# A change to a kernel

A Trainium2 kernel in raw Bass. Each change is traced through the code before it is run; then its result is given, and at the end why.

## The inputs

From the reference program:

~~~python
kernel_name = 'mk_metaformer_d4_conv_nhwc256_r2_9624d7'
~~~

The reference program's inputs, by name, type and shape:

~~~text
x: float32 [8, 32, 32, 128]
L0_conv_w1: float32 [128, 16]
L0_conv_b1: float32 [16]
L0_conv_w2: float32 [16, 128]
L0_conv_b2: float32 [128]
L0_conv_gamma: float32 [128]
L0_conv_beta: float32 [128]
L0_conv_moving_mean: float32 [128]
L0_conv_moving_var: float32 [128]
L0_ffn_gate_w: float32 [128, 8]
L0_ffn_gate_b: float32 [8]
L0_ffn_w1: float32 [8, 128, 512]
L0_ffn_b1: float32 [8, 512]
L0_ffn_w2: float32 [8, 512, 128]
L0_ffn_b2: float32 [8, 128]
L1_conv_W1: float32 [128, 32]
L1_conv_b1: float32 [32]
L1_conv_W2: float32 [32, 72]
L1_conv_b2: float32 [72]
L1_ffn_Wg: float32 [128, 8]
L1_ffn_bg: float32 [8]
L1_ffn_W1: float32 [8, 128, 512]
L1_ffn_b1: float32 [8, 512]
L1_ffn_W2: float32 [8, 512, 128]
L1_ffn_b2: float32 [8, 128]
L2_conv_base_weight: float32 [128, 128]
L2_conv_spline_weight: float32 [128, 128, 9]
L2_conv_spline_scaler: float32 [128, 128]
L2_conv_bn_base_gamma: float32 [128]
L2_conv_bn_base_beta: float32 [128]
L2_conv_bn_base_mean: float32 [128]
L2_conv_bn_base_var: float32 [128]
L2_conv_bn_spline_gamma: float32 [128]
L2_conv_bn_spline_beta: float32 [128]
L2_conv_bn_spline_mean: float32 [128]
L2_conv_bn_spline_var: float32 [128]
L2_ffn_gate_w: float32 [128, 8]
L2_ffn_gate_b: float32 [8]
L2_ffn_W1: float32 [8, 128, 256]
L2_ffn_b1: float32 [8, 256]
L2_ffn_W2: float32 [8, 256, 128]
L2_ffn_b2: float32 [8, 128]
L3_conv_W: float32 [128, 128]
L3_ffn_gate_w: float32 [128, 16]
L3_ffn_gate_b: float32 [16]
L3_ffn_w1: float32 [16, 128, 256]
L3_ffn_w2: float32 [16, 128, 256]
L3_ffn_w3: float32 [16, 256, 128]
~~~

## The kernel

This version passes the check below. Parts that the changes do not touch are left out, as marked.

~~~python
from contextlib import ExitStack
import numpy as np
import concourse.bass as bass
from concourse import mybir
ALU = mybir.AluOpType
ACT = mybir.ActivationFunctionType
AX = mybir.AxisListType
F32 = mybir.dt.float32
BF16 = mybir.dt.bfloat16
I32 = mybir.dt.int32
P = 128
C = 128
B, HH, WW = 8, 32, 32
IMG = HH * WW
N = B * IMG
NT = N // P
TPB = IMG // P
# ... lines 18 to 29 left out
class Sem:
    def __init__(self, handle):
        self.h = handle
        self.base = 0
class Chain:
    def __init__(self, eng, sem, before):
        self.eng, self.sem, self.before, self.n = eng, sem, before, 0
    def note(self, ins):
        self.n += 1
        ins.then_inc(self.sem.h, 1)
    def settle(self):
        self.eng.wait_ge(self.sem.h, self.before + self.n)
    def link(self, ins):
        self.note(ins)
        self.settle()
# ... lines 45 to 66 left out
class Core:
    def __init__(self, nc, ctx, ins, out):
        self.nc, self.ctx, self.ins, self.out = nc, ctx, ins, out
        self.sems = {}
        def sb(name, shape, dt=F32):
            return ctx.enter_context(nc.sbuf_tensor(name, shape, dt))
        self.sb = sb
        self.x = sb("residual", [P, NT, C])
        self.ch = sb("channel_major", [P, B * 34 * 34])
        self.rows0 = sb("rows_first_choice", [P, NT, ROW])
        self.rows1 = sb("rows_second_choice", [P, NT, ROW])
        self.wts = sb("expert_weights", [P, 12288])
        self.ps = ctx.enter_context(nc.psum_tensor("psum", [P, 8, BANK], F32))
        self.xn = self.flat(self.rows0)[:, 0:N].rearrange("p (t c) -> p t c", c=C)
        self.mixed = self.flat(self.rows1)[:, 0:N]
        self.ident = sb("identity", [P, P])
        self.tri = sb("upper_triangle", [P, P], BF16)
        self.ones = sb("ones_square", [P, P], BF16)
        self.rank = sb("expert_rank", [P, EMAX])
        self.region = sb("region_start", [P, EMAX])
        self.partition = sb("partition_index", [P, 1])
        self.tile_no = sb("tile_number", [P, 144])
        self.token_id = sb("token_id", [P, NT, 2], I32)
        self.token_id1 = sb("token_id_one_choice", [P, NT], I32)
        self.pad_rows = sb("pad_rows", [P, ROW])
        self.zeros = sb("zeros", [P, C])
        self.eps = sb("epsilons", [P, 4])
        self.eps3, self.eps5, self.eps6, self.eps7 = (self.eps[:, j:j + 1] for j in range(4))
        self.stats = sb("bn_stats", [P, NT, 6])
        self.mean = sb("mean", [P, NT])
        self.var4 = sb("four_variances", [P, NT])
        self.rstd = sb("rstd", [P, NT])
        self.counts = sb("expert_counts", [P, EMAX])
        self.tile_expert = sb("tile_expert", [1, 144], I32)
        self.tile_row = sb("tile_row", [1, 144], I32)
        self.dispatched = nc.dram_tensor("dispatched", (EMAX * REGION + P, ROW), F32, kind="Internal").ap()
        self.returned = nc.dram_tensor("returned", (N * 2, C), F32, kind="Internal").ap()
# ... lines 104 to 106 left out
    def sem(self, name):
        if name not in self.sems:
            self.sems[name] = Sem(self.ctx.enter_context(self.nc.semaphore(name)))
        return self.sems[name]
    def advance(self, **counts):
        for name, n in counts.items():
            self.sems[name].base += n
def constants(k):
# ... lines 115 to 119 left out
    with ExitStack() as ctx, nc.Block() as block:
# ... lines 121 to 134 left out
        def _(dve):
            dve.memset(k.ident[:], 0.0).then_inc(s_set.h, 1)
# ... lines 137 to 162 left out
    k.advance(const_set=5, const_made=8, x_loaded=16 * (B + 2))
STAT_OPS = 6
def finish_stats(dve, k, ch, tiles=slice(0, NT)):
# ... lines 166 to 174 left out
    ch.link(dve.scalar_tensor_tensor(out=var4, in0=spare, scalar=4.0 / C, in1=var4, op0=ALU.mult, op1=ALU.add))
def norm_mixer(k, layer):
# ... lines 177 to 185 left out
    def when(name, n):
        return s[name].h, s[name].base + n
    with ExitStack() as ctx, nc.Block() as block:
# ... lines 189 to 206 left out
        def _(dve):
            if layer == 0:
                dve.memset(k.ch[:], 0.0).then_inc(s["border_cleared"].h, 1)
            for b in range(B):
                ch = Chain(dve, s["norm_step"], s["norm_step"].base + b * per)
                tiles = slice(b * TPB, (b + 1) * TPB)
# ... lines 213 to 234 left out
        def _(pe):
            for b in range(B):
# ... lines 237 to 240 left out
                for t in range(TPB):
                    bank, at = 2 * (b % 2) + t // 4, (t % 4) * P
# ... lines 243 to 245 left out
        def _(act):
            act.wait_ge(*when("norm_step", B * per + STAT_OPS))
            act.activation(k.rstd[:], k.var4[:], ACT.Sqrt, bias=k.eps6, scale=0.25).then_inc(s["root_ready"].h, 1)
# ... lines 249 to 251 left out
            def normalise(b):
                for t in range(b * TPB + 3, (b + 1) * TPB, 4):
                    ins = act.activation(k.xn[:, t, :], k.x[:, t, :], ACT.Identity, scale=k.rstd[:, t:t + 1],
                                         bias=k.var4[:, t:t + 1])
# ... lines 256 to 269 left out
    k.advance(norm_step=B * per + STAT_OPS, root_ready=1, rstd_ready=2, norm_most=B, norm_rest=B, turned=B,
# ... lines 271 to 273 left out
    if choices == 2:
        k.advance(choices_added=B)
    if layer == 0:
        k.advance(border_cleared=1)
def ffn_inputs(k, layer):
    i = k.ins
    if layer == 0:
        return i["L0_ffn_gate_w"], i["L0_ffn_gate_b"], i["L0_ffn_w1"], i["L0_ffn_b1"], i["L0_ffn_w2"], i["L0_ffn_b2"]
    if layer == 1:
        return i["L1_ffn_Wg"], i["L1_ffn_bg"], i["L1_ffn_W1"], i["L1_ffn_b1"], i["L1_ffn_W2"], i["L1_ffn_b2"]
    if layer == 2:
        return i["L2_ffn_gate_w"], i["L2_ffn_gate_b"], i["L2_ffn_W1"], i["L2_ffn_b1"], i["L2_ffn_W2"], i["L2_ffn_b2"]
    return i["L3_ffn_gate_w"], i["L3_ffn_gate_b"], i["L3_ffn_w1"], i["L3_ffn_w2"], i["L3_ffn_w3"], None
ROUTE_STATS = 1 + TPB + STAT_OPS
FIRST_IMAGES = [6, 6, 4, 6]
# ... lines 289 to 306 stand in the diff
        self.s = {n: k.sem(n) for n in names}
        taken = 0
        def sb(name, shape, dt=F32):
            nonlocal taken
            size = int(np.prod(shape[1:]))
            if room is None or dt == BF16 or taken + size > room.shape[1]:
                return ctx.enter_context(nc.sbuf_tensor(f"{name}_{layer}", shape, dt))[:]
            view = room[:, taken:taken + size]
# ... lines 315 to 340 left out
        self.ntf = sb("tiles", [P, E])
# ... lines 342 to 353 left out
    def when(self, name, n):
        return self.s[name].h, self.s[name].base + n
# ... lines 356 to 359 left out
    def load_gate(self, sp):
        gate_w, gate_b = ffn_inputs(self.k, self.layer)[:2]
# ... lines 362 to 364 left out
    def load_weights(self, sp):
        for dst, src in expert_weight_loads(self.k, self.layer):
# ... lines 367 to 373 left out
        for j, table in enumerate((k.tile_expert, k.tile_row)):
            sp.dma_start(table[0:1, lo:hi], self.plani[0:hi - lo, part, j:j + 1]).then_inc(self.s["table_loaded"].h, 16)
        sp.wait_ge(*self.when("table_loaded", 32 * (part + 1)))
# ... lines 377 to 382 stand in the diff
            pe.wait_ge(*self.when("place_step", (b - 1) * self.place_ops + 2))
        mixed = self.mixed(b)
        for t in range(TPB):
            bank, at = (self.BANK_A, self.BANK_B)[t // 4], (t % 4) * P
            ins = pe.transpose(self.k.ps[:, bank, at:at + P], mixed[:, t * P:(t + 1) * P], self.k.ident[:])
        ins.then_inc(self.s["mix_turned"].h, 1)
    def turn_rows(self, pe, b):
        pe.wait_ge(*self.when("rows_ready", b + 1))
        for t in range(TPB):
            bank, at = (self.BANK_A, self.BANK_B)[t // 4], (t % 4) * P
            ins = pe.transpose(self.k.ps[:, bank, at:at + P], self.k.rows0[:, b * TPB + t, 0:C], self.k.ident[:])
        ins.then_inc(self.s["rows_turned"].h, 1)
    def gate(self, pe, b):
# ... lines 396 to 398 left out
        pe.wait_ge(*self.when("rows_kept", b + 1))
        for t in range(TPB):
            ins = pe.matmul(self.k.ps[:, self.BANK_B, t * E:(t + 1) * E], self.turned[:, t * P:(t + 1) * P], self.gw[:],
# ... lines 402 to 415 left out
        ch = Chain(dve, self.s["route_reset"], self.s["route_reset"].base)
# ... lines 417 to 429 left out
    def half_added(self, b, h):
        return self.when("add_step", b * self.stat_ops + 1 + h * (1 + TPB // 2))
    def add_half(self, dve, b, h):
        k = self.k
        ch = Chain(dve, self.s["add_step"], self.s["add_step"].base + b * self.stat_ops + h * (1 + TPB // 2))
        dve.wait_ge(*self.mixed_ready(b, h))
        tiles = slice(b * TPB + h * TPB // 2, b * TPB + (h + 1) * TPB // 2)
        xs = k.x[:, tiles, :].rearrange("p t c -> p (t c)")
        ch.link(dve.tensor_tensor(xs, xs, self.halves(h), ALU.add))
        for t in range(tiles.start, tiles.stop):
            ch.note(dve.bn_stats(k.stats[:, t, :], k.x[:, t, :]))
        return ch
    def add(self, dve, b):
        if self.halves:
            ch = self.add_half(dve, b, 1)
            ch.settle()
            finish_stats(dve, self.k, ch, slice(b * TPB, (b + 1) * TPB))
# ... lines 447 to 461 stand in the diff
        dve.reciprocal(k.rstd[:, tiles], k.rstd[:, tiles]).then_inc(self.s["route_rstd"].h, 1)
        dve.wait_ge(*self.when("route_rstd", b + 1))
        for t in range(b * TPB, (b + 1) * TPB):
            ins = dve.tensor_scalar(k.rows0[:, t, 0:C], k.x[:, t, :], k.mean[:, t:t + 1], k.rstd[:, t:t + 1],
                                    ALU.subtract, ALU.mult)
        ins.then_inc(self.s["rows_ready"].h, 1)
        self.address(dve, b)
    def invert(self, dve, b):
        k, tiles = self.k, slice(b * TPB, (b + 1) * TPB)
        dve.wait_ge(*self.when("route_root", b + 1))
        dve.reciprocal(k.rstd[:, tiles], k.rstd[:, tiles]).then_inc(self.s["route_rstd"].h, 1)
        dve.wait_ge(*self.when("route_rstd", 2 * b + 1))
        dve.scalar_tensor_tensor(out=k.var4[:, tiles], in0=k.mean[:, tiles], scalar=-1.0, in1=k.rstd[:, tiles],
                                 op0=ALU.mult, op1=ALU.mult).then_inc(self.s["route_rstd"].h, 1)
        self.address(dve, b)
    def address(self, dve, b):
        k, tiles = self.k, slice(b * TPB, (b + 1) * TPB)
        for c in range(self.K):
            src = k.token_id1[:, tiles] if self.K == 1 else k.token_id[:, tiles, c]
            dve.tensor_copy(self.rows[c][:].bitcast(I32)[:, tiles, C], src)
    def choose(self, dve, b):
        k, E, K = self.k, self.E, self.K
        lg, lg2, oh, top, ex, msk = self.lg, self.lg2, self.oh, self.top, self.ex, self.msk
        ch = Chain(dve, self.s["choose_step"], self.s["choose_step"].base + b * self.choose_ops)
# ... lines 486 to 508 left out
    def place(self, dve, b):
        k, E, K, f = self.k, self.E, self.K, self.f
        oh, pos, tmp, exo, wsum = self.oh, self.pos, self.tmp, self.exo, self.wsum
        tiles = slice(b * TPB, (b + 1) * TPB)
        ch = Chain(dve, self.s["place_step"], self.s["place_step"].base + b * self.place_ops)
# ... lines 514 to 536 left out
        dve.tensor_copy(k.rows0[:, tiles, C + 1], w0).then_inc(self.s["slots_ready"].h, 1)
        if K == 2:
            dve.tensor_tensor(k.rows1[:, tiles, C + 1], w0, exo[:, :, E], ALU.mult).then_inc(self.s["slots_ready"].h, 1)
# ... lines 540 to 546 left out
        ch.note(dve.scalar_tensor_tensor(out=self.seg_tmp[:, 0, 0:n], in0=here, scalar=mine, in1=self.seg_step[:, 0:n],
                                         op0=ALU.is_le, op1=ALU.mult, accum_out=tile))
        ch.link(dve.scalar_tensor_tensor(out=self.seg_tmp[:, 1, 0:n], in0=here, scalar=mine, in1=jumps,
                                         op0=ALU.is_le, op1=ALU.mult, accum_out=row))
# ... lines 551 to 553 left out
    def plan_first(self, dve):
        k, E = self.k, self.E
        whole = self.seg_len[:, 0:E]
        ch = Chain(dve, self.s["plan_step"], self.s["plan_step"].base)
        dve.wait_ge(*self.when("place_step", self.first_images * self.place_ops))
# ... lines 559 to 565 left out
    def plan_second(self, dve):
        k, E, n = self.k, self.E, 2 * self.E
        whole, start, jump = self.seg_len[:, 0:E], self.seg_start, self.seg_jump
        ch = Chain(dve, self.s["plan_step"], self.s["plan_step"].base + self.plan_ops)
        dve.wait_ge(*self.when("place_step", B * self.place_ops))
# ... lines 571 to 577 left out
        ch.note(dve.tensor_tensor(self.seg_len[:, E:n], self.ntf[:], whole, ALU.subtract))
        ch.link(dve.scalar_tensor_tensor(out=start[:, E:n], in0=whole, scalar=float(P), in1=start[:, 0:E], op0=ALU.mult,
                                         op1=ALU.add))
        ch.note(dve.tensor_tensor_scan(self.seg_end[:], self.seg_ones[:], self.seg_len[:], 0.0, ALU.mult, ALU.add))
        ch.link(dve.tensor_tensor(jump[:], start[:, 1:n + 1], start[:, 0:n], ALU.subtract))
        ch.link(dve.scalar_tensor_tensor(out=jump[:], in0=self.seg_len[:], scalar=float(-P), in1=jump[:], op0=ALU.mult,
# ... lines 584 to 589 stand in the diff
        act.activation(k.rstd[:, tiles], k.var4[:, tiles], ACT.Sqrt, bias=k.eps5,
                       scale=0.25).then_inc(self.s["route_root"].h, 1)
    def normalise(self, act, b):
        k = self.k
        act.wait_ge(*self.when("route_rstd", 2 * b + 2))
        for t in range(b * TPB, (b + 1) * TPB):
            ins = act.activation(k.rows0[:, t, 0:C], k.x[:, t, :], ACT.Identity, scale=k.rstd[:, t:t + 1],
                                 bias=k.var4[:, t:t + 1])
        ins.then_inc(self.s["rows_ready"].h, 1)
    def keep_rows(self, act, b):
        k, tiles = self.k, slice(b * TPB, (b + 1) * TPB)
        act.wait_ge(*self.when("rows_turned", b + 1))
        if b:
            act.wait_ge(*self.when("logits_ready", b))
        act.activation(self.turned[:], k.ps[:, self.BANK_A:self.BANK_B + 1, :].rearrange("p a n -> p (a n)"),
                       ACT.Copy).then_inc(self.s["rows_kept"].h, 1)
        if self.K == 2:
            act.activation(k.rows1[:, tiles, 0:C], k.rows0[:, tiles, 0:C], ACT.Copy).then_inc(self.s["rows_copied"].h, 1)
# ... lines 608 to 618 left out
    def slots_known(self, pool, b):
        K = self.K
# ... lines 621 to 639 left out
    def scalar_between(self, act, b, n, after):
        for step, part in zip(after, (self.root, self.keep_rows, self.exp)):
            if b and n == step:
# ... lines 643 to 649 stand in the diff
                       place_step=B * self.place_ops, slots_ready=K * B, rows_sent=16 * NT * K, pads_ready=1, pads_sent=16 * E,
                       plan_step=self.plan_ops, route_reset=self.reset_ops, plan_ready=2, table_loaded=64)
def expert_weight_loads(k, layer):
    f = FFN[layer]
    E, F = f["E"], f["F"]
    _, _, w1, b1, w2, b2 = ffn_inputs(k, layer)
    first, second = expert_weight_views(k, layer)
# ... lines 657 to 663 left out
def expert_weight_views(k, layer):
    f = FFN[layer]
# ... lines 666 to 677 left out
class Experts:
    PSX, PSH, PSY = 0, 2, 4
    HB = 4
    def __init__(self, k, layer, ctx, route):
        nc, f = k.nc, FFN[layer]
        self.k, self.layer, self.f, self.route, self.tail = k, layer, f, route, TAILS[layer]
        self.E, self.K, self.F = E, K, F = f["E"], f["K"], f["F"]
        self.T = N * K // P + E
        self.J = J = F // P
        self.gated, self.guard = f["gated"], f["guard"]
        self.wide = wide = 2 * F if f["gated"] else F
        self.b1, self.b2 = (None, None) if f["gated"] else (ffn_inputs(k, layer)[3], ffn_inputs(k, layer)[5])
        self.first, self.second = expert_weight_views(k, layer)
        self.vector_copies = not f["gated"] and not f["guard"]
        self.split = (route.first_tiles - 1) // RING
        names = ("x_turned", "x_copied", "w_copied", "hidden_ready", "act_ready", "gated_ready", "y_ready", "y_read", "y_guarded",
                 "guard_step", "bias_columns", "bias_rows", "bias_weighted")
        self.s = {n: k.sem(n) for n in names}
        self.s_row = [k.sem(f"slot_rows{r}") for r in range(RING)]
        self.s_out = [k.sem(f"results_sent{r}") for r in range(RING)]
        self.loads = 16 * len(expert_weight_loads(k, layer))
        self.uses = [len(range(r, self.T, RING)) for r in range(RING)]
        taken = {0: 0, 1: 0}
        def room(rows, a, n):
            at = taken[rows]
            taken[rows] += a * n
            assert taken[rows] <= route.first_images * TPB * ROW
            return k.flat((k.rows0, k.rows1)[rows])[:, at:at + a * n].rearrange("p (a n) -> p a n", n=n)
        self.rt, self.ys = room(1, RING, ROW), room(1, RING, C)
        self.xt, self.wc, self.hs = room(0, 2, C), room(0, 2, wide), room(0, self.HB, F)
        self.gs = room(0, self.HB, F) if f["gated"] else self.hs
        if f["guard"]:
            self.gm = room(0, 6, C)
            self.carry = ctx.enter_context(nc.sbuf_tensor("guard_carry", [P, 2], F32))
        if self.b2 is not None:
            self.b2rows, self.wb = room(0, E, C), room(0, 4, C)
            self.bcol = ctx.enter_context(nc.sbuf_tensor(f"bias_columns_{layer}", [P, E * J], F32))
    def when(self, name, n):
        return self.s[name].h, self.s[name].base + n
# ... lines 717 to 723 left out
    def tiles(self, eng, step):
# ... lines 725 to 742 left out
        k, route = self.k, self.route
# ... lines 744 to 777 left out
    def tensor(self, pe):
        k, f, route, s_row = self.k, self.f, self.route, self.s_row
        def turn_rows(t, u):
            pe.wait_ge(s_row[u].h, s_row[u].base + (t - u) * (16 // RING) + 16)
            pe.transpose(k.ps[:, self.PSX + u % 2, 0:P], self.rt[:, u, 0:C], k.ident[:]).then_inc(self.s["x_turned"].h, 1)
# ... lines 783 to 800 left out
        back, rows, gate, rank = self.tail["pe"]
        def step(t, u, last):
            at = t if isinstance(t, int) else -1
# ... lines 804 to 822 left out
    def scalar(self, act):
        k, f, route = self.k, self.f, self.route
        def copy_weights(t, u):
# ... lines 826 to 828 left out
            act.activation(self.wc[:, u % 2, :], self.first[:, bass.ds(e, 1), :].rearrange("p a f -> p (a f)"),
                           ACT.Copy).then_inc(self.s["w_copied"].h, 1)
        def activate(t, u):
# ... lines 832 to 842 left out
            for j in range(self.J):
                cols = slice(j * P, (j + 1) * P)
                ins = act.activation(self.hs[:, u % self.HB, cols], k.ps[:, self.PSH + u % 2, cols], f["act"],
                                     bias=self.bcol[:, bass.ds(e * self.J + j, 1)])
            ins.then_inc(self.s["act_ready"].h, 1)
            act.activation(self.wb[:, u % 4, :], self.b2rows[:, bass.ds(e, 1), :].rearrange("p a c -> p (a c)"), ACT.Copy,
                           scale=self.rt[:, u, C + 1:C + 2]).then_inc(self.s["bias_weighted"].h, 1)
        root, keep, exp = self.tail["act"]
        def step(t, u, last):
            at = t if isinstance(t, int) else -1
            if not last and not self.vector_copies:
                copy_weights(t + 1, (u + 1) % RING)
            if at == root:
                route.root(act, B - 1)
                if route.scalar_norm:
                    route.normalise(act, B - 1)
            if at == keep:
                route.keep_rows(act, B - 1)
# ... lines 861 to 866 stand in the diff
        if self.b2 is not None:
            act.wait_ge(*self.when("bias_columns", 16))
            act.wait_ge(*self.when("bias_rows", 16))
        if not self.vector_copies:
            copy_weights(0, 0)
        self.tiles(act, step)
    def vector(self, dve):
        k, f, route = self.k, self.f, self.route
# ... lines 875 to 890 left out
        def scale(t, u):
# ... lines 892 to 916 left out
        add, norm, choose, place, plan = self.tail["dve"]
        def step(t, u, last):
            at = t if isinstance(t, int) else -1
# ... lines 920 to 951 left out
        k, route, T = self.k, self.route, self.T
# ... lines 953 to 967 left out
    def done(self):
        k, T = self.k, self.T
        k.advance(x_turned=T, x_copied=T, w_copied=0 if self.vector_copies else T, hidden_ready=T, act_ready=T,
                  y_ready=T, y_read=T, weights_loaded=self.loads)
        if self.gated:
            k.advance(gated_ready=T)
        if self.guard:
            k.advance(guard_step=3 * T, y_guarded=T)
        if self.b2 is not None:
            k.advance(bias_columns=16, bias_rows=16, bias_weighted=T)
# ... lines 978 to 981 left out
    for j, v in enumerate(vectors):
        sp.dma_start(dst[:, j:j + 1], v.rearrange("(c a) -> c a", a=1)).then_inc(sem.h, 16)
def mixer_fractal(k):
# ... lines 985 to 991 stand in the diff
    slope_scale = 0.1 / LN2
    norm_scale = slope_scale * float(np.sqrt(5.0) * LN2)
    ch4 = k.ch[:].rearrange("p (b h w) -> p b h w", b=B, h=34)
    inner = ch4[:, :, 1:33, 1:33]
    slope = k.flat(k.rows0).rearrange("p (b n) -> p b n", b=B)[:, :, 0:IMG]
    energy = k.mixed.rearrange("p (b n) -> p b n", b=B)
    with ExitStack() as ctx, nc.Block() as block:
        def sb(name, shape, dt=F32):
            return ctx.enter_context(nc.sbuf_tensor(name, shape, dt))
        w = k.wts[:]
        taken = 0
        def grid(rows, cols):
            nonlocal taken
            at, taken = taken, taken + rows * cols
            return w[:, at:at + rows * cols].rearrange("p (h w) -> p h w", w=cols)
        wide2, s2, wide4, s4, wide8, s8 = (grid(r, c) for r, c in ((34, 33), (33, 37), (37, 35), (35, 43), (43, 39),
                                                                   (40, 40)))
        assert taken <= 9216
        log_store = sb("logs", [P, 4 * IMG + 8 * WW])
        logs = log_store[:, 0:4 * IMG].rearrange("p (a n) -> p a n", a=4)
        wide16 = log_store[:, 3 * IMG:].rearrange("p (h w) -> p h w", w=WW)
        s16 = wide16[:, 0:HH, :]
        minus = sb("minus_identity", [P, P])
# ... lines 1015 to 1022 left out
        inv = sb("range_inverse", [P, B])
        lowest = sb("lowest", [P, B])
        sums = sb("slope_sums", [P, B])
        sq = sb("squeezed", [P, B])
# ... lines 1027 to 1034 stand in the diff
            load_columns(sp, s["mix_loaded"], vec, [i["L0_conv_b2"], i["L0_conv_gamma"], i["L0_conv_beta"],
                                                    i["L0_conv_moving_mean"], i["L0_conv_moving_var"]])
            sp.dma_start(w1[:], i["L0_conv_w1"]).then_inc(s["mix_loaded"].h, 16)
            sp.dma_start(w2[:], i["L0_conv_w2"]).then_inc(s["mix_loaded"].h, 16)
# ... lines 1039 to 1041 left out
            ex.sync_early(sp)
            route.load_gate(sp)
            route.load_weights(sp)
            ex.sync(sp)
        BOX = 9
        PRE = 6
        @block.vector
        def _(dve):
            ch = Chain(dve, s["mix_v"], s["mix_v"].base)
            dve.tensor_scalar(minus[:], k.ident[:], -1.0, None, ALU.mult).then_inc(s["mix_minus"].h, 1)
            ch.note(dve.tensor_reduce(rng[:, 0, :], inner, AX.XY, ALU.max))
            ch.link(dve.tensor_reduce(rng[:, 1, :], inner, AX.XY, ALU.min))
# ... lines 1054 to 1059 left out
            assert ch.n == PRE
            def make_slope(b):
                dve.wait_ge(*when("mix_squares", 5 * b + 3))
                dve.scalar_tensor_tensor(out=slope[:, b, :], in0=contrast[0], scalar=3.0, in1=slope[:, b, :], op0=ALU.mult,
                                         op1=ALU.add, accum_out=sums[:, b:b + 1]).then_inc(s["mix_sim"].h, 1)
            def make_energy(b):
                c2 = Chain(dve, s["mix_energy"], s["mix_energy"].base + b * 3)
                dve.wait_ge(*when("mix_squares", 5 * b + 4))
                c2.link(dve.tensor_tensor(sqr[0], sqr[0], sqr[1], ALU.add))
                c2.link(dve.tensor_tensor(sqr[0], sqr[0], sqr[2], ALU.add))
                dve.wait_ge(*when("mix_squares", 5 * (b + 1)))
                c2.link(dve.tensor_tensor(energy[:, b, :], sqr[0], energy[:, b, :], ALU.mult))
            for b in range(B):
                ch = Chain(dve, s["mix_v"], s["mix_v"].base + PRE + b * BOX)
                if b == 0:
                    dve.wait_ge(*when("mix_zeroed", 1))
# ... lines 1076 to 1101 left out
                assert ch.n == BOX
# ... lines 1103 to 1106 left out
            ch = Chain(dve, s["mix_prep"], s["mix_prep"].base)
            dve.wait_ge(*when("mix_sim", B))
            dve.wait_ge(*when("mix_loaded", 16 * 8))
            ch.link(dve.tensor_scalar(sq[:], sums[:], slope_scale / IMG, None, ALU.mult))
            dve.wait_ge(*when("mix_sq1", 1))
            ch.link(dve.reciprocal(bn[:, 1:2], bn[:, 0:1]))
            ch.link(dve.tensor_tensor(bn[:, 1:2], bn[:, 1:2], vec[:, 1:2], ALU.mult))
            ch.link(dve.tensor_tensor(bn[:, 2:3], bn[:, 1:2], vec[:, 3:4], ALU.mult))
            ch.link(dve.tensor_tensor(bn[:, 2:3], vec[:, 2:3], bn[:, 2:3], ALU.subtract))
# ... lines 1116 to 1145 stand in the diff
            pool.wait_ge(*when("mix_range", 1))
            pool.partition_all_reduce(rngall[:].rearrange("p a b -> p (a b)"), rng[:].rearrange("p a b -> p (a b)"), P,
                                      bass.bass_isa.ReduceOp.max).then_inc(s["mix_allmax"].h, 1)
# ... lines 1149 to 1151 left out
        def _(act):
            views = (s2[:, 1:33, 3:35], s4[:, 2:34, 6:38], s8[:, 4:36, 4:36], s16)
            act.activation(w[:, 0:taken], k.zeros[:, 0:1].to_broadcast([P, taken]), ACT.Copy).then_inc(s["mix_zeroed"].h, 1)
            def log(b, j):
# ... lines 1156 to 1158 left out
                act.activation(logs[:, j, :].rearrange("p (h w) -> p h w", w=WW), views[j], ACT.Ln,
                               bias=k.eps7).then_inc(s["mix_logs"].h, 1)
            def squares(b):
                if b:
                    act.wait_ge(*when("mix_energy", 3 * b))
                for j, scale in ((1, 0.5 ** 0.5), (0, 0.5 ** 0.5), (2, 0.5)):
                    act.wait_ge(*when("mix_contrast", 3 * b + (1, 0, 2).index(j) + 1))
                    act.activation(sqr[j], contrast[j], ACT.Square, scale=scale).then_inc(s["mix_squares"].h, 1)
                    if j == 1:
                        act.activation(slope[:, b, :], contrast[1], ACT.Copy).then_inc(s["mix_squares"].h, 1)
            def square_slope(b):
                act.wait_ge(*when("mix_sim", b + 1))
                act.activation(energy[:, b, :], slope[:, b, :], ACT.Square, scale=norm_scale).then_inc(s["mix_squares"].h, 1)
# ... lines 1172 to 1182 left out
            act.activation(bn[:, 0:1], vec[:, 4:5], ACT.Sqrt, bias=k.eps3).then_inc(s["mix_sq1"].h, 1)
            act.wait_ge(*when("mix_mm", 1))
            act.activation(hid[:], k.ps[0:RED, 0, 0:B], ACT.Relu, bias=b1[:]).then_inc(s["mix_excite"].h, 1)
            act.wait_ge(*when("mix_mm", 2))
            act.activation(exc[:], k.ps[:, 1, 0:B], ACT.Sigmoid, bias=vec[:, 0:1]).then_inc(s["mix_excite"].h, 1)
# ... lines 1188 to 1205 stand in the diff
                if b + 1 < B:
                    gates(b + 1)
                if b:
# ... lines 1209 to 1211 left out
        def _(pe):
            pe.wait_ge(*when("mix_minus", 1))
            plus = k.ident[:]
            terms = {1: ((plus, 2), (minus[:], 1)), 0: ((plus, 3), (minus[:], 0)),
                     2: ((plus, 3), (plus, 0), (minus[:], 2), (minus[:], 1))}
            for b in range(B):
                pe.wait_ge(*when("mix_logs", 4 * b + 3))
                if b:
                    pe.wait_ge(*when("mix_squares", 5 * b))
                    pe.wait_ge(*when("mix_sim", b))
                for n, (j, parts) in enumerate(terms.items()):
                    if n == 1:
                        pe.wait_ge(*when("mix_logs", 4 * b + 4))
                    for half in range(2):
                        for m, (weights, scale) in enumerate(parts):
# ... lines 1227 to 1231 left out
            pe.wait_ge(*when("mix_prep", 1))
            pe.wait_ge(*when("mix_squares", 5 * B))
            pe.matmul(k.ps[0:RED, 0, 0:B], w1[:], sq[:], start=True, stop=True).then_inc(s["mix_mm"].h, 1)
            pe.wait_ge(*when("mix_excite", 1))
            pe.matmul(k.ps[:, 1, 0:B], w2[:], hid[:], start=True, stop=True).then_inc(s["mix_mm"].h, 1)
# ... lines 1237 to 1244 left out
def mixer_involution(k):
# ... lines 1246 to 1256 left out
    def when(name, n):
        return s[name].h, s[name].base + n
    ch4 = k.ch[:].rearrange("p (b h w) -> p b h w", b=B, h=34)
    with ExitStack() as ctx, nc.Block() as block:
        def sb(name, shape, dt=F32):
            return ctx.enter_context(nc.sbuf_tensor(name, shape, dt))
# ... lines 1263 to 1276 left out
        def mixed(b):
            return mixed_first if b == 0 else k.ch[:, (b - 1) * 34 * 34:(b - 1) * 34 * 34 + IMG]
        route = Router(k, 1, ctx, mixed, lambda b: (s["inv_stored"], s["inv_stored"].base + 2 * (b + 1)))
# ... lines 1280 to 1360 left out
        def _(act):
            act.wait_ge(*when("inv_loaded", loads))
            def bias(b, half):
# ... lines 1364 to 1367 left out
                act.activation(hid_a[:, half, :], k.ps[:, 0, :], ACT.Identity, bias=b1[:]).then_inc(s["inv_part"].h, 1)
                act.wait_ge(*when("inv_part", 5 * h + 1))
                act.activation(hid_b[0:RED, half, :], hid_a[0:RED, half, :], ACT.Copy).then_inc(s["inv_part"].h, 1)
                act.wait_ge(*when("inv_rest", 3 * h + 1))
                act.activation(hid_b[RED:2 * RED, half, :], rest[RED:2 * RED, :], ACT.Copy).then_inc(s["inv_part"].h, 1)
                act.activation(hid_a[2 * RED:P, half, :], rest[2 * RED:P, :], ACT.Copy).then_inc(s["inv_part"].h, 1)
                act.activation(hid_b[2 * RED:3 * RED, half, :], rest[2 * RED:3 * RED, :], ACT.Copy).then_inc(s["inv_part"].h, 1)
            def store(b, half):
                act.wait_ge(*when("inv_sum", b * PER + (half + 1) * TAPS))
                act.activation(mixed(b)[:, half * BANK:(half + 1) * BANK], k.ps[:, 4 + half, :],
                               ACT.Copy).then_inc(s["inv_stored"].h, 1)
# ... lines 1379 to 1393 left out
        def _(dve):
# ... lines 1395 to 1416 left out
            def leave(b, half):
# ... lines 1418 to 1421 left out
                dve.scalar_tensor_tensor(out=rest[:], in0=k.ps[:, 0, :], scalar=b1[:], in1=hid_a[:, half, :], op0=ALU.add,
                                         op1=ALU.subtract).then_inc(s["inv_rest"].h, 1)
            def third(b, half):
                dve.wait_ge(*when("inv_part", 5 * (2 * b + half) + 5))
                g1, g3 = slice(RED, 2 * RED), slice(3 * RED, P)
                dve.tensor_tensor(hid_b[g1, half, :], rest[g1, :], hid_b[g1, half, :], ALU.subtract).then_inc(s["inv_rest"].h, 1)
                dve.tensor_tensor(hid_b[g3, half, :], rest[g3, :], hid_a[g3, half, :], ALU.subtract).then_inc(s["inv_rest"].h, 1)
# ... lines 1429 to 1449 left out
def mixer_spline(k):
# ... lines 1451 to 1458 left out
    def when(name, n):
        return s[name].h, s[name].base + n
    with ExitStack() as ctx, nc.Block() as block:
        def sb(name, shape, dt=F32):
            return ctx.enter_context(nc.sbuf_tensor(name, shape, dt))
# ... lines 1464 to 1475 left out
        room = k.wts[:, used:used + 8 * IMG].rearrange("p (a n) -> p a n", n=IMG)
# ... lines 1477 to 1479 left out
        route = Router(k, 2, ctx, lambda b: k.ch[:, b * IMG:(b + 1) * IMG],
                       lambda b: (s["spl_mixed"], s["spl_mixed"].base + b + 1))
# ... lines 1482 to 1501 left out
        def _(dve):
# ... lines 1503 to 1537 left out
            def bends(b):
                if b >= 2:
                    dve.wait_ge(*when("spl_used", b - 1))
                for j in range(BENDS):
                    dve.tensor_scalar(basis(b)[:, j, :], k.ch[:, b * IMG:(b + 1) * IMG], bend[:, j:j + 1], 0.0,
                                      ALU.subtract, ALU.max).then_inc(s["spl_basis"].h, 1)
            def add_base(b):
                dve.wait_ge(*when("spl_used", b + 1))
                dve.wait_ge(*when("spl_silu", b + 1))
                both = k.ps[:, 2 + 2 * (b % 2):4 + 2 * (b % 2), :].rearrange("p a n -> p (a n)")
# ... lines 1548 to 1551 left out
            dve.tensor_tensor(level[:, 1:2], level[:, 0:1], k.ps[:, 0, 0:1], ALU.subtract).then_inc(s["spl_level"].h, 1)
# ... lines 1553 to 1564 left out
        def _(act):
            act.wait_ge(*when("spl_loaded", 16 * 11))
            for j in range(2):
                act.activation(bn[:, j, 0:1], vec[:, 4 * j + 3:4 * j + 4], ACT.Sqrt, bias=k.eps3).then_inc(s["spl_root"].h, 1)
            act.wait_ge(s["spl_v"].h, s["spl_v"].base + k.spline_pre)
            act.wait_ge(*when("spl_wturned", 1))
            for t in range(TERMS):
                act.activation(spt[:, t, :], k.ps[:, 4, t * P:(t + 1) * P], ACT.Identity,
                               scale=rng[:, 2:3]).then_inc(s["spl_wcopied"].h, 1)
            for b in range(B):
# ... lines 1575 to 1579 left out
                act.activation(silu[:, b % 2, :], k.ps[:, 0:2, :].rearrange("p a n -> p (a n)"), ACT.Silu, scale=bn[:, 0, 1:2],
                               bias=bn[:, 0, 2:3]).then_inc(s["spl_silu"].h, 1)
# ... lines 1582 to 1624 left out
def mixer_attention(k):
# ... lines 1626 to 1629 left out
    def when(name, n):
        return s[name].h, s[name].base + n
# ... lines 1632 to 1635 left out
    with ExitStack() as ctx, nc.Block() as block:
        def sb(name, shape, dt=F32):
            return ctx.enter_context(nc.sbuf_tensor(name, shape, dt))
# ... lines 1639 to 1641 left out
        route = Router(k, 3, ctx, None, lambda b, h: when("att_y", b * PER + (h + 1) * KEYS),
                       halves=lambda h: k.ps[:, 4 + h, :])
# ... lines 1644 to 1662 left out
        def _(act):
# ... lines 1664 to 1667 left out
            def root(b):
                v = ssq[:, b * TPB:(b + 1) * TPB]
                act.wait_ge(*when("att_norm", 2 * b + 1))
                act.activation(v, v, ACT.Sqrt).then_inc(s["att_root"].h, 1)
            def values(b, u):
                act.wait_ge(*when("att_value", b + 1))
                act.activation(val[:, b, :], k.ps[:, 4 + 2 * u:6 + 2 * u, :].rearrange("p a n -> p (a n)"),
                               ACT.Copy).then_inc(s["att_vcopied"].h, 1)
                act.wait_ge(*when("att_turned", b + 1))
                act.activation(xft[:, b * IMG:(b + 1) * IMG], k.ps[:, 2 * u:2 * u + 2, :].rearrange("p a n -> p (a n)"),
                               ACT.Copy).then_inc(s["att_copied"].h, 1)
# ... lines 1679 to 1727 left out
        def _(pe):
            pe.wait_ge(*when("att_loaded", 16))
            def values(b, u):
                if past(b, 2):
                    pe.wait_ge(*when("att_copied", b - 1))
                for t in range(TPB):
                    bank, at = 4 + 2 * u + t // 4, (t % 4) * P
# ... lines 1735 to 1738 left out
                for t in range(TPB):
                    bank, at = 2 * u + t // 4, (t % 4) * P
# ... lines 1741 to 1751 left out
            def gather(g):
# ... lines 1753 to 1756 left out
                for t in range(TPB // 2):
                    ins = pe.matmul(k.ps[:, 4 + h, t * P:(t + 1) * P], r2[g % 3][:, t * P:(t + 1) * P],
                                    val[:, b, j * P:(j + 1) * P], start=(j == 0 and t == 0), stop=(j == KEYS - 1),
                                    skip_group_check=True)
# ... lines 1761 to 1771 left out
def finish(k):
# ... lines 1773 to 1776 left out
    with ExitStack() as ctx, nc.Block() as block:
# ... lines 1778 to 1789 left out
        def _(dve):
            for b in range(B):
                dve.wait_ge(s_each[b].h, s_each[b].base + 16)
                xs = k.x[:, b * TPB:(b + 1) * TPB, :]
                for c in range(2):
                    dve.tensor_tensor(xs, xs, buf[b // 4][:, b % 4, :, c * C:(c + 1) * C], ALU.add).then_inc(s_add.h, 1)
# ... lines 1796 to 1801 left out
        for layer in range(4):
# ... lines 1803 to 1820 left out
    arrays, ins = {}, {}
# ... lines 1822 to 1824 left out
        ins[name] = nc.dram_tensor(f"in_{name}", a.shape, F32, kind="ExternalInput").ap()
# ... lines 1826 to 1829 left out
~~~

## The check

Each version is built for the chip and then run in the instruction-level simulator with its race detector on. The run must end, and the outputs must be finite and agree with the reference within bounds. A version can fail by a data race, a semaphore race, a deadlock, NaN or inf, wrong values, a read of memory that it has not written, or a refusal by the build. The simulator fills memory that was never written with NaN and refuses most reads of bytes that still belong to an earlier tile.

## Change 1, to the kernel above

~~~diff
--- before.py
+++ after.py
@@ -289,18 +289,19 @@
 FIRST_TILES = [8 * 6 - 8, 16 * 6 - 16, 16 * 4 - 8, 16 * 6 - 16]
 class Router:
     BANK_A, BANK_B = 6, 7
-    def __init__(self, k, layer, ctx, mixed, mixed_ready, room=None, scalar_norm=False, halves=None):
+    def __init__(self, k, layer, ctx, mixed, mixed_ready, room=None, scalar_norm=False, halves=None, folded=None):
         nc, f = k.nc, FFN[layer]
         self.k, self.nc, self.layer, self.f = k, nc, layer, f
         self.mixed, self.mixed_ready, self.scalar_norm, self.halves = mixed, mixed_ready, scalar_norm, halves
-        self.stat_ops = ROUTE_STATS + (1 if halves else 0)
+        self.folded = folded
+        self.stat_ops = ROUTE_STATS + (1 if halves else -1 if folded else 0)
         self.E, self.K = E, K = f["E"], f["K"]
         self.T = N * K // P + E
         self.first_images, self.first_tiles = FIRST_IMAGES[layer], FIRST_TILES[layer]
         self.G = E + K - 1
         self.choose_ops = 7 if K == 1 else 14
         self.place_ops = 3 + 3 * K + 2 + (4 if f["capacity"] else 0)
-        names = ("mix_turned", "add_step", "route_root", "route_rstd", "rows_ready", "rows_turned", "rows_kept",
+        names = ("mix_turned", "sum_kept", "add_step", "route_root", "route_rstd", "rows_ready", "rows_turned", "rows_kept",
                  "rows_copied", "gate_loaded", "logits_ready", "choose_step", "chosen", "exp_ready", "ranked",
                  "place_step", "slots_ready", "rows_sent", "pads_ready", "pads_sent", "weights_loaded", "plan_step", "route_reset",
                  "plan_ready", "table_loaded")
@@ -377,6 +378,11 @@
     def turn_back(self, pe, b):
         if self.halves:
             return
+        if self.folded:
+            if b:
+                pe.wait_ge(*self.when("place_step", (b - 1) * self.place_ops + 2))
+            self.folded(pe, b).then_inc(self.s["mix_turned"].h, 1)
+            return
         sem, n = self.mixed_ready(b)
         pe.wait_ge(sem.h, n)
         if b:
@@ -447,15 +453,18 @@
             return
         k, tiles = self.k, slice(b * TPB, (b + 1) * TPB)
         ch = Chain(dve, self.s["add_step"], self.s["add_step"].base + b * self.stat_ops)
-        dve.wait_ge(*self.when("mix_turned", b + 1))
-        xs = k.x[:, tiles, :].rearrange("p t c -> p (t c)")
-        both = k.ps[:, self.BANK_A:self.BANK_B + 1, :].rearrange("p a n -> p (a n)")
-        ch.link(dve.tensor_tensor(xs, xs, both, ALU.add))
+        if self.folded:
+            dve.wait_ge(*self.when("sum_kept", b + 1))
+        else:
+            dve.wait_ge(*self.when("mix_turned", b + 1))
+            xs = k.x[:, tiles, :].rearrange("p t c -> p (t c)")
+            both = k.ps[:, self.BANK_A:self.BANK_B + 1, :].rearrange("p a n -> p (a n)")
+            ch.link(dve.tensor_tensor(xs, xs, both, ALU.add))
         for t in range(b * TPB, (b + 1) * TPB):
             ch.note(dve.bn_stats(k.stats[:, t, :], k.x[:, t, :]))
         ch.settle()
         finish_stats(dve, k, ch, tiles)
-        assert ch.n == ROUTE_STATS
+        assert ch.n == self.stat_ops
     def norm(self, dve, b):
         k, tiles = self.k, slice(b * TPB, (b + 1) * TPB)
         dve.wait_ge(*self.when("route_root", b + 1))
@@ -584,6 +593,12 @@
                                          op1=ALU.add))
         self.columns(ch, dve, 1, n)
         self.plan_ops += ch.n
+    def keep_sum(self, act, b):
+        k, tiles = self.k, slice(b * TPB, (b + 1) * TPB)
+        act.wait_ge(*self.when("mix_turned", b + 1))
+        act.activation(k.x[:, tiles, :].rearrange("p t c -> p (t c)"),
+                       k.ps[:, self.BANK_A:self.BANK_B + 1, :].rearrange("p a n -> p (a n)"),
+                       ACT.Copy).then_inc(self.s["sum_kept"].h, 1)
     def root(self, act, b):
         k, tiles = self.k, slice(b * TPB, (b + 1) * TPB)
         act.wait_ge(*self.when("add_step", (b + 1) * self.stat_ops))
@@ -643,7 +658,7 @@
                 part(act, b - 1)
     def done(self):
         E, K = self.E, self.K
-        self.k.advance(mix_turned=0 if self.halves else B, add_step=B * self.stat_ops, route_root=B,
+        self.k.advance(mix_turned=0 if self.halves else B, sum_kept=B if self.folded else 0, add_step=B * self.stat_ops, route_root=B,
                        route_rstd=2 * B if self.scalar_norm else B, rows_ready=B, rows_turned=B,
                        rows_kept=B, rows_copied=B if K == 2 else 0, gate_loaded=32, logits_ready=B,
                        choose_step=B * self.choose_ops, chosen=B, exp_ready=B, ranked=B,
@@ -861,6 +876,8 @@
             if at == exp:
                 route.exp(act, B - 1)
             activate(t, u)
+        if route.folded:
+            route.keep_sum(act, B - 1)
         self.weights_here(act)
         act.wait_ge(*route.when("table_loaded", 32))
         act.wait_ge(self.s_row[0].h, self.s_row[0].base + 16)
@@ -985,7 +1002,7 @@
     nc, i = k.nc, k.ins
     RED = i["L0_conv_w1"].shape[1]
     names = ("mix_loaded", "mix_v", "mix_range", "mix_allmax", "mix_logs", "mix_contrast", "mix_squares", "mix_energy",
-             "mix_sq1", "mix_prep", "mix_zeroed", "mix_mm", "mix_excite", "mix_sig", "mix_root", "mix_sim", "mix_used", "mix_minus")
+             "mix_sq1", "mix_prep", "mix_zeroed", "mix_mm", "mix_excite", "mix_sig", "mix_root", "mix_diagonal", "mix_sim", "mix_used", "mix_minus")
     s = {n: k.sem(n) for n in names}
     def when(name, n):
         return s[name].h, s[name].base + n
@@ -1027,8 +1044,21 @@
         hid = sb("squeeze_hidden", [RED, B])
         exc = sb("excite", [P, B])
         bn = sb("bn_scale", [P, 4])
-        route = Router(k, 0, ctx, lambda b: energy[:, b, :], lambda b: (s["mix_used"], s["mix_used"].base + b + 1),
-                       room=w[:, 8192:10024], scalar_norm=True)
+        diagonal = logs[:, 2, :].rearrange("p (b c) -> p b c", b=B)
+        def fold(pe, b):
+            for t in range(TPB):
+                pe.matmul(k.ps[:, 6 + t // 4, (t % 4) * P:(t % 4 + 1) * P], k.ident[:], k.x[:, b * TPB + t, :],
+                          start=(t % 4 == 0), stop=False, skip_group_check=True)
+            pe.wait_ge(*when("mix_diagonal", b + 1))
+            for t in range(TPB):
+                pe.matmul(k.ps[:, 6 + t // 4, (t % 4) * P:(t % 4 + 1) * P], inner[:, b, 4 * t:4 * t + 4, :],
+                          diagonal[:, b, :], start=False, stop=False, skip_group_check=True)
+            pe.wait_ge(*when("mix_used", b + 1))
+            for t in range(TPB):
+                ins = pe.matmul(k.ps[:, 6 + t // 4, (t % 4) * P:(t % 4 + 1) * P], energy[:, b, t * P:(t + 1) * P], minus[:],
+                                start=False, stop=True, skip_group_check=True)
+            return ins
+        route = Router(k, 0, ctx, None, None, room=w[:, 8192:10024], scalar_norm=True, folded=fold)
         ex = Experts(k, 0, ctx, route)
         @block.sync
         def _(sp):
@@ -1116,30 +1146,28 @@
             ch.link(dve.tensor_scalar(bn[:, 3:4], bn[:, 1:2], slope_scale, None, ALU.mult))
             dve.wait_ge(*when("mix_excite", 2))
             route.reset(dve)
-            BLEND = 4
+            BLEND = 3
             def picture(v):
                 return v.rearrange("p (h w) -> p h w", w=WW)
             for b in range(B):
                 at, sig = energy[:, b, :], sqr[b % 2]
+                c2 = Chain(dve, s["mix_sim"], s["mix_sim"].base + B + b * BLEND)
+                dve.wait_ge(*when("mix_sig", 2 * b + 1))
+                c2.note(dve.scalar_tensor_tensor(out=picture(logs[:, 1, :]), in0=inner[:, b], scalar=exc[:, b:b + 1],
+                                                 in1=picture(sig), op0=ALU.mult, op1=ALU.subtract))
                 if b:
                     route.add(dve, b - 1)
+                    route.invert(dve, b - 1)
                 dve.wait_ge(*when("mix_root", 2 * b + 2))
-                c2 = Chain(dve, s["mix_sim"], s["mix_sim"].base + B + b * BLEND)
-                if b:
-                    route.invert(dve, b - 1)
                 c2.link(dve.reciprocal(logs[:, 0, :], at))
-                c2.note(dve.tensor_tensor(logs[:, 0, :], slope[:, b, :], logs[:, 0, :], ALU.mult))
-                c2.link(dve.scalar_tensor_tensor(out=picture(logs[:, 1, :]), in0=inner[:, b], scalar=exc[:, b:b + 1],
-                                                 in1=picture(sig), op0=ALU.mult, op1=ALU.subtract))
+                dve.wait_ge(*when("mix_sig", 2 * b + 2))
+                c2.link(dve.tensor_tensor(logs[:, 0, :], slope[:, b, :], logs[:, 0, :], ALU.mult))
                 if b:
                     route.choose(dve, b - 1)
-                c2.link(dve.tensor_tensor(logs[:, 0, :], logs[:, 0, :], logs[:, 1, :], ALU.mult))
                 assert c2.n == BLEND
-                dve.scalar_tensor_tensor(out=picture(at), in0=inner[:, b], scalar=exc[:, b:b + 1], in1=picture(logs[:, 0, :]),
-                                         op0=ALU.mult, op1=ALU.subtract).then_inc(s["mix_used"].h, 1)
+                dve.tensor_tensor(at, logs[:, 0, :], logs[:, 1, :], ALU.mult).then_inc(s["mix_used"].h, 1)
                 if b:
                     route.place(dve, b - 1)
-                dve.wait_ge(*when("mix_used", b + 1))
             ex.vector(dve)
         @block.gpsimd
         def _(pool):
@@ -1188,18 +1216,20 @@
             act.wait_ge(*when("mix_energy", 3 * B))
             act.wait_ge(*when("mix_prep", 6))
             def gates(b):
+                act.activation(energy[:, b, :], energy[:, b, :], ACT.Sqrt).then_inc(s["mix_root"].h, 1)
+                act.wait_ge(*when("mix_root", 2 * b + 1))
+                act.activation(energy[:, b, :], energy[:, b, :], ACT.Identity, bias=k.eps7).then_inc(s["mix_root"].h, 1)
                 if b >= 2:
                     act.wait_ge(*when("mix_used", b - 1))
                 act.activation(sqr[b % 2], slope[:, b, :], ACT.Sigmoid, scale=bn[:, 3:4],
                                bias=bn[:, 2:3]).then_inc(s["mix_sig"].h, 1)
                 act.wait_ge(*when("mix_sig", 2 * b + 1))
                 act.activation(slope[:, b, :], slope[:, b, :], ACT.Square, scale=norm_scale).then_inc(s["mix_sig"].h, 1)
-                act.activation(energy[:, b, :], energy[:, b, :], ACT.Sqrt).then_inc(s["mix_root"].h, 1)
-                act.wait_ge(*when("mix_root", 2 * b + 1))
-                act.activation(energy[:, b, :], energy[:, b, :], ACT.Identity, bias=k.eps7).then_inc(s["mix_root"].h, 1)
+                act.activation(diagonal[:, b, :], k.ident[:], ACT.Copy, scale=exc[:, b:b + 1]).then_inc(s["mix_diagonal"].h, 1)
             gates(0)
             for b in range(B):
                 if b:
+                    route.keep_sum(act, b - 1)
                     route.root(act, b - 1)
                     route.normalise(act, b - 1)
                     route.keep_rows(act, b - 1)
~~~

### Trace

1. Inventory, in diff order.
- Router init: adds `folded`; `stat_ops` becomes `ROUTE_STATS - 1` when folded; new semaphore `sum_kept`.
- `turn_back`: the folded branch waits on `place_step`, then calls `folded`, which increments `mix_turned`.
- `add`: the folded branch waits on `sum_kept` instead of adding; the assert now uses `stat_ops`.
- `keep_sum`: ACT copies PSUM banks 6 and 7 into `k.x`.
- `done`: advances `sum_kept`.
- Experts `scalar`: `keep_sum(act, B - 1)` before the tiles.
- Mixer: `mix_diagonal`, `diagonal` in `logs[:, 2]`, three matmul groups in `fold`.
- DVE loop: BLEND is 3, order changed, the `mix_used` wait removed.
- ACT: `gates` reordered, diagonal write added, `keep_sum` added.

2. Algebra. Old: `at = inner*exc - (slope/root)*(inner*exc - sig)`, transposed and added to x. New: `at = logs0*logs1` is the subtracted product. The fold gives `ident.T @ x = x`, then `inner.T @ diag(exc)`, then `energy.T @ (-I)`. The sum is x + inner*exc - product. For t=3, rows 12..15 of 32 pixels are pixels 384..511, matching `energy[:, b, 384:512]`. The values agree.

3. Shapes and legality. `diagonal` is 1024 columns split 8 x 128. The stationary `inner[:, b, 4*t:4*t+4, :]` has 4 x 32 = 128 elements, with partitions from dim 0. Outputs are 128 fp32 columns: t=0..3 in bank 6, t=4..7 in bank 7. ACT reads PSUM and writes fp32 SBUF, both allowed; `ACT.Copy` with a [P,1] scale already occurs for `wb`.

4. Do the start flags lose partial sums? Start is set only at t=0 and t=4 of the first group. By the Trainium skill's PSUM page, that clears the bank's bits; t=1..3 overwrite disjoint columns because their bits are clear. Both starts come before any accumulation in their bank. The second and third groups use start False and add. No later start falls inside the sum.

5. Can fold write banks 6 and 7 early? The identity matmuls no longer wait for `mix_used`. At b=0, PE has passed `mix_prep` 1, which follows DVE's wait `mix_sim` B, and `mix_squares` 5B, so every contrast read has ended wherever those banks lie. At b=1 the wait is `place_step` 2, the second step of place(0), after choose(0). At b=7 it is 6*place_ops+2. The old `mix_used` increment came before place(b-1), so the `place_step` wait was already the later DVE guard. ACT's read in `keep_rows` is followed by `gate`'s `rows_kept` wait. This closes.

6. `k.x`: fold(b) reads image b; `keep_sum(b)` writes it after `mix_turned` b+1, carried by the last matmul. bn_stats waits on `sum_kept` b+1. `turn_rows(b)` overwrites the banks only after `rows_ready`, which comes from normalise, itself after root, whose `add_step` wait requires that sum. Ordered.

7. Counts. Folded add has 8 bn_stats + 6 = 14 = 15 - 1; root waits (b+1)*14. The chain base is b*14. `c2` counts note 1, reciprocal 2, multiply 3, so BLEND 3 holds and bases are B, B+3, ..., B+21. This mixer runs for layer 0, and no later printed wait uses that base.

8. DVE reads. Reciprocal settles at c2 count 2, covering the note that writes `logs[:, 1]`. The multiply settles at 3 before the final product. The root is read after `mix_root` 2b+2, sig after `mix_sig` 2b+1, and squared slope after 2b+2. Increments are now Sqrt then Identity, Sigmoid then Square, matching those thresholds: b=0 gives 2, 1, 2; b=7 gives 16, 15, 16.

9. Does the removed wait expose something? At b=1 the first DVE write to `logs[:, 1]` follows product(0), which reads it. This is write-after-read on one queue, same order of elements; the skill's VectorE page says a next operation does not start until the pipe empties, while warning only that read-after-write remains unsafe. PE reads energy after `mix_used` b+1, incremented by the product itself. The new `at` has no DVE reader needing the removed wait.

10. ACT reuse. gates(2) overwrites `sqr[0]` after `mix_used` 1, which follows the stt reading it. gates(7) waits for 6. Sqrt and Identity now precede that wait, but they touch only energy of their own b, finished by `mix_energy` 3B. `diagonal` overwrites `logs[:, 2]`: PE's last reads fed `mix_contrast`, then squares, then `mix_energy` 24. `exc` was written by ACT; before its use as scale, ACT runs Sqrt and Identity and waits on `mix_root` and `mix_sig` from later instructions, and the queue is strict FIFO.

11. Does normalise overwrite slope too soon? `slope[:, b]` shares rows0 with image b. It is read before product(b), and normalise(b) waits for invert(b) in the next DVE iteration. Energy[7] occupies rows1 columns 7168..8191, while expert room is asserted within the first 6 images (6*8*ROW) of a layout whose image 7 starts at 56*ROW. Since energy uses stride 1024, the exact margin depends on ROW and RING; the same span was read by the former transpose under the same `mix_used` plus `place_step` guards.

12. Deadlock inside the mixer, middle trip b=3: ACT `keep_sum(2)` waits for fold(2), needing diagonal 3 from gates(2), `mix_used` 3 from DVE trip 2, and place(1) step 2. gates(2) was issued in ACT trip 1. DVE trip 2 needs sum_kept 2, root, and logits for image 1, from ACT trip 2 and PE, plus `mix_sig` 6 already issued. DVE trip 3 issues its stt, then waits for `sum_kept` 3. No cycle.

13. Last image. `keep_sum(7)` now stands before ACT's first tile, so ACT blocks until fold(7). If PE calls `turn_back(pe, B-1)` only after a tile that needs `act_ready`, a cycle arises. The deciding lines, PE's call order, are left out. The dependencies printed for fold(7) itself are `mix_diagonal` 8, `mix_used` 8 and place(6), all produced before the expert tiles of ACT and DVE, including exp(6). Nothing printed puts an ACT tile before the fold.

14. Weighing. No certain fault is found. The riskiest new wait is ACT's pre-tile `keep_sum(7)`; its printed producers all precede the tiles, but PE's position stays unproved. The riskiest new access, the early PSUM write, is closed by the `place_step` wait and, at b=0, by `mix_squares` 5B. The forecast is a pass, with deadlock the main alternative.

Verdict before the run: it passes the check (chance of passing: 69 in 100).

### Result

The version was refused by the build.

~~~text
AssertionError: matmul: the stationary operand (lhsT) lowers to [[9248, 128], [34, 4], [1, 32]], which must be a [K, M] pattern with exactly one free dimension (got 3 dims including the partition dim); slice or rearrange lhsT so its free dims merge (the compiler back end: "RHS AP can only have one free dimension")
  line 1241, in mixer_fractal: @block.tensor
  line 1268, in _: route.turn_back(pe, b)
  line 384, in turn_back: self.folded(pe, b).then_inc(self.s["mix_turned"].h, 1)
  line 1054, in fold: pe.matmul(k.ps[:, 6 + t // 4, (t % 4) * P:(t % 4 + 1) * P], inner[:, b, 4 * t:4 * t + 4, :],
~~~

## Trying a fix

The refused operand is the `lhsT` of the second matmul group in `fold`. `inner[:, b, 4 * t:4 * t + 4, :]` covers 128 partitions, four rows at step 34 and 32 pixels at step 1. A padded row holds 34 columns, so the rows do not merge, while a stationary operand may have only one free dimension. Step 3 counted 4 x 32 = 128 elements and missed this. The other two groups use `k.ident` and contiguous slices of `energy`.

This repair supplies 128 adjacent pixels. ACT already writes `logs[:, 2, :]`; its 1024 columns hold one whole image of `inner * exc`, for which the moving operand is the identity. Images then share that buffer, so the write of image b belongs after `keep_sum(b - 1)`, not in `gates(b)`, which is issued one trip earlier.

~~~diff
--- before.py
+++ after.py
@@ -1045,5 +1045,5 @@
         exc = sb("excite", [P, B])
         bn = sb("bn_scale", [P, 4])
-        diagonal = logs[:, 2, :].rearrange("p (b c) -> p b c", b=B)
+        scaled = logs[:, 2, :]
         def fold(pe, b):
             for t in range(TPB):
@@ -1052,6 +1052,6 @@
             pe.wait_ge(*when("mix_diagonal", b + 1))
             for t in range(TPB):
-                pe.matmul(k.ps[:, 6 + t // 4, (t % 4) * P:(t % 4 + 1) * P], inner[:, b, 4 * t:4 * t + 4, :],
-                          diagonal[:, b, :], start=False, stop=False, skip_group_check=True)
+                pe.matmul(k.ps[:, 6 + t // 4, (t % 4) * P:(t % 4 + 1) * P], scaled[:, t * P:(t + 1) * P],
+                          k.ident[:], start=False, stop=False, skip_group_check=True)
             pe.wait_ge(*when("mix_used", b + 1))
             for t in range(TPB):
@@ -1226,9 +1226,11 @@
                 act.wait_ge(*when("mix_sig", 2 * b + 1))
                 act.activation(slope[:, b, :], slope[:, b, :], ACT.Square, scale=norm_scale).then_inc(s["mix_sig"].h, 1)
-                act.activation(diagonal[:, b, :], k.ident[:], ACT.Copy, scale=exc[:, b:b + 1]).then_inc(s["mix_diagonal"].h, 1)
             gates(0)
             for b in range(B):
                 if b:
                     route.keep_sum(act, b - 1)
+                act.activation(scaled.rearrange("p (h w) -> p h w", w=WW), inner[:, b], ACT.Copy,
+                               scale=exc[:, b:b + 1]).then_inc(s["mix_diagonal"].h, 1)
+                if b:
                     route.root(act, b - 1)
                     route.normalise(act, b - 1)
~~~

Each stationary slice is now 128 adjacent columns, and the products are still `inner * exc`. `keep_sum(b - 1)` waits for `mix_turned` b, raised by the last matmul of `fold(b - 1)`, so the shared buffer is free before ACT rewrites it. `mix_diagonal` still reaches b + 1 once per image, and `keep_sum(b - 1)` does not depend on the new copy. The build had stopped before simulation, so a race or the unproved last-image wait on `keep_sum(7)` may still show. Chance of passing: 70 in 100.

The patched version failed with a data race.

~~~text
RaceCondition: Single-core race (core 0)
WRITE(logs) without proper synchronization with prior op READ(logs) which is DVE instruction #267, but this WRITE is only synchronized with DVE instructions through #266.
Prior Instruction I-1756 : DVE TensorTensor wait:S[mix_sim]>=11 out=[dt.float32@rows_second_choice_set:[[8320, 128], [1, 1024]]] in=[dt.float32@logs_set:[[4352, 128], [1, 1024]], dt.float32@logs_set+1024:[[4352, 128], [1, 1024]]] op=AluOpType.mult  update:S[mix_used]++1
[cut]
~~~

### A second try, on top of the first

The build now accepts `fold`: the first fault is gone, and a race it hid shows. The message's prior instruction is the product of image 0, since `mix_sim` 11 is B + BLEND = 8 + 3. It reads `logs[:, 0, :]` and `logs[:, 1, :]` and raises `mix_used`. The identity of the WRITE is cut, but the only printed writer ordered no further than the multiply before that product is the early `scalar_tensor_tensor` into `logs[:, 1, :]` of trip 1.

Trip 0 runs no `route.place` after the product, and `mix_sig` 3 says nothing of DVE. Step 9 let this write-after-read rest on the queue. The deleted wait on `mix_used` b + 1 ordered it, and must return at the trip's end, where it also covers the later write of `logs[:, 0, :]`.

~~~diff
--- before.py
+++ after.py
@@ -1169,4 +1169,5 @@
                 if b:
                     route.place(dve, b - 1)
+                dve.wait_ge(*when("mix_used", b + 1))
             ex.vector(dve)
         @block.gpsimd
~~~

After trip b the DVE now waits for its own product b, so the next trip's writes to `logs[:, 0, :]` and `logs[:, 1, :]` are ordered after its reads. The increment is already issued on the same queue, so the wait adds no cycle and changes no count. The remaining risk lies beyond trip 0: the order of PE's left-out tail against `keep_sum(7)`, or another access not yet reached by the simulator. Chance of passing: 80 in 100.

The patched version passed the check.

The pass confirms both repairs in the simulator, together; no chip ran it. The patch cures the refusal and the race. It gives up the `exc` diagonal on PE: ACT scales 1024 columns per image where it wrote 128. The first trip-end wait is the one that the race called for; the later trips' waits were not tested alone. Waiting just before the `scalar_tensor_tensor` would also order that write. `mix_sig` 3 does follow DVE work for which ACT waited earlier, up to `mix_prep` 6; what it does not follow is the product of image 0.

## Why change 1 failed

The rule is the builder's: a stationary operand must be `[K, M]` with one free dimension, so its rows have to merge. Before the change the operand to be turned was the dense `energy`, and in the printed lines of this mixer the padded image went only to DVE, which took it as rows.

The second rule is the race detector's: a DVE write over bytes that an earlier DVE instruction reads needs a wait that covers that instruction's completion, or an explicit drain; program order on the queue does not count. Until the change, each trip ended with that wait, on `mix_used`.

On a chip. The build refuses this version, so no program exists and nothing reaches a chip.

The trace in hindsight. Step 3 visited the operand and passed it on its element count and partition dimension. It never wrote out the steps. Every other lhsT added in `fold` (`k.ident[:]`, `energy[:, b, t * P:(t + 1) * P]`) is one contiguous run.

Step 9 is the second miss. It closed the rewrite of `logs[:, 1]` after `product(0)` on the statement that the next VectorE operation waits for the pipe to empty, but the same page of the Trainium skill says that an operation that is not held starts earlier. The first try's run reported a race on that product's reads, and the patched version, with the wait back, passes.

The forecast named deadlock as the main alternative. The patched version keeps `keep_sum(7)` before ACT's tiles and ends, so the cycle that step 13 left open does not arise there.

To carry over. When a change makes a slice, such as one of a padded or windowed buffer, the stationary operand of a matmul, write out its step and count for each dimension and check that the free ones merge into one; a correct element count does not show it. When it deletes a wait on an engine's own work, find for every trip, the first included, what else orders each later conflicting access: a write after that work's reads, and a read or a write after its writes.
